# A change to a kernel

A Trainium2 kernel in Tile for eight cores. Each change is traced through the code before it is run; then its result is given, and at the end why.

## The inputs

From the reference program:

~~~python
kernel_name = 'mk_seq_preln_d2_jaxref_r8_156705'
~~~

The reference program's inputs, by name, type and shape, before any split over the cores:

~~~text
L0_attn_x: bfloat16 [2, 512, 512]
L0_attn_Wq: bfloat16 [512, 512]
L0_attn_Wk: bfloat16 [512, 128]
L0_attn_Wv: bfloat16 [512, 128]
L0_attn_Wo: bfloat16 [512, 512]
L0_ffn_w1q: bfloat16 [1376, 128]
L0_ffn_a1: bfloat16 [2, 512]
L0_ffn_b1: bfloat16 [1376, 2]
L0_ffn_w3q: bfloat16 [1376, 128]
L0_ffn_a3: bfloat16 [2, 512]
L0_ffn_b3: bfloat16 [1376, 2]
L0_ffn_w2q: bfloat16 [512, 344]
L0_ffn_a2: bfloat16 [2, 1376]
L0_ffn_b2: bfloat16 [512, 2]
L1_attn_wq: bfloat16 [512, 4096]
L1_attn_wk: bfloat16 [512, 1024]
L1_attn_wv: bfloat16 [512, 1024]
L1_attn_wo: bfloat16 [4096, 512]
L1_ffn_w_gate_up: bfloat16 [2752, 512]
L1_ffn_w_down: bfloat16 [512, 1376]
~~~

## The kernel

This version passes the check below. Parts that the changes do not touch are left out, as marked.

~~~python
import numpy as np
import ml_dtypes
import concourse.bass as bass
from concourse import mybir
A = mybir.AluOpType
AF = mybir.ActivationFunctionType
BF = mybir.dt.bfloat16
F32 = mybir.dt.float32
NPBF = ml_dtypes.bfloat16
ALL8 = ("core_a", "core_b", "hbm")
GROUPS = [list(range(8))]
NEG = -1.0e30
EPS = 1e-5
KO = [0, 512, 896, 1152]
def input_shard_spec():
    return {
        "L0_attn_x": ("core_a", None, None),
        "L1_attn_wq": (None, ALL8),
        "L1_attn_wk": (None, ALL8),
        "L1_attn_wv": (None, ALL8),
        "L1_ffn_w_gate_up": (ALL8, None),
        "L1_ffn_w_down": (ALL8, None),
    }
def _tables():
# ... lines 25 to 29 left out
    HD = 128
# ... lines 31 to 36 left out
    f1 = sc[:, None] * t[None, :]
# ... lines 38 to 58 left out
def kernel(tc, ins, outs):
    nc = tc.nc
    out = outs[0]
    T = _tables()
    d_rope0 = nc.inline_tensor(T["rope0"], name="rope0_tab")
    d_own = nc.inline_tensor(T["own"], name="own_tab")
    d_msk = nc.inline_tensor(T["msk"], name="msk_tab")
# ... lines 66 to 69 left out
    with ExitStack() as es:
        es.enter_context(nc.allow_low_precision(reason="bf16 operands, fp32 accumulation"))
        es.enter_context(nc.allow_non_contiguous_dma(reason="tiny lora factors"))
        P = es.enter_context(tc.sbuf_pool(name="persist", bufs=1))
        W = es.enter_context(tc.sbuf_pool(name="work", bufs=2))
# ... lines 75 to 78 left out
        def pA():
            return psA.tile([128, 512], F32, name="pA")
        def pB():
            return psB.tile([128, 512], F32, name="pB")
        def pC():
            return psC.tile([128, 512], F32, name="pC")
        def pCb():
            return psC.tile([128, 1024], BF, name="pC")
        def pP():
            return psP.tile([128, 512], F32, name="pP")
        def pPb():
            return psP.tile([128, 1024], BF, name="pP")
        pid = nc.partition_id()
        xb = P.tile([128, 4, 512], BF, name="xb", tag="e0")
        xo = P.tile([128, 512], BF, name="xo")
        cst = P.tile([128, 384], BF, name="cst")
        ident, A32, mask1 = cst[:, 0:128], cst[:, 128:256], cst[:, 256:384]
# ... lines 96 to 99 left out
        wkv = P.tile([128, 4, 256], BF, name="wkv")
        nc.sync.dma_start(out=wkv[:, :, 0:128], in_=ins["L0_attn_Wk"].rearrange("(c p) d -> p c d", p=128))
        nc.scalar.dma_start(out=wkv[:, :, 128:256], in_=ins["L0_attn_Wv"].rearrange("(c p) d -> p c d", p=128))
        rope0 = P.tile([128, 4, 32], F32, name="rope0")
        nc.sync.dma_start(out=rope0[:], in_=d_rope0.rearrange("(i p) f -> p i f", p=128))
        wq0 = P.tile([128, 4, 512], BF, name="wq0", tag="e2")
        nc.sync.dma_start(out=wq0[:], in_=ins["L0_attn_Wq"].rearrange("(c p) d -> p c d", p=128))
        ropeo = P.tile([128, 32], F32, name="ropeo")
        nc.gpsimd.dma_start(out=ropeo[:], in_=d_own[bass.ds(pid * 128, 128), :])
        mt0 = P.tile([128, 512], BF, name="mt0")
        maskB = mt0[:, 384:512]
        nc.gpsimd.dma_start(out=maskB, in_=d_msk[bass.ds(pid * 128, 128), :])
        wgu_s = P.tile([128, 3, 512], BF, name="wgu_s", tag="k3")
        wgu = ins["L1_ffn_w_gate_up"]
        nc.sync.dma_start(out=wgu_s[:, 0:2, :], in_=wgu[0:256, :].rearrange("(t p) d -> p t d", p=128))
        nc.sync.dma_start(out=wgu_s[0:88, 2, :], in_=wgu[256:344, :])
        wd_s = P.tile([64, 1376], BF, name="wd_s", tag="k4")
        nc.sync.dma_start(out=wd_s[:], in_=ins["L1_ffn_w_down"][:, :])
        w13 = P.tile([128, 2, 11, 128], BF, name="w13", tag="e5")
        for g, nm in enumerate(("L0_ffn_w1q", "L0_ffn_w3q")):
            nc.sync.dma_start(out=w13[:, g, 0:10, :], in_=ins[nm][0:1280, :].rearrange("(t p) d -> p t d", p=128))
            nc.sync.dma_start(out=w13[0:96, g, 10, :], in_=ins[nm][1280:1376, :])
        w2s = P.tile([128, 4, 344], BF, name="w2s")
# ... lines 123 to 126 left out
        wo0 = P.tile([128, 4, 512], BF, name="wo0", tag="e3")
# ... lines 128 to 130 left out
        a13 = P.tile([4, 512], BF, name="a13")
        for g, (na, nb) in enumerate((("L0_ffn_a1", "L0_ffn_b1"), ("L0_ffn_a3", "L0_ffn_b3"))):
            nc.sync.dma_start(out=a13[2 * g : 2 * g + 2, :], in_=ins[na][:, :])
        a2s = P.tile([2, 1376], BF, name="a2s")
        b2t = P.tile([128, 512], BF, name="b2t")
# ... lines 136 to 138 left out
        wq1 = P.tile([128, 4, 512], BF, name="wq1")
        nc.sync.dma_start(out=wq1[:], in_=ins["L1_attn_wq"].rearrange("(c p) d -> p c d", p=128))
        wkv1 = P.tile([128, 4, 256], BF, name="wkv1")
        nc.sync.dma_start(out=wkv1[:, :, 0:128], in_=ins["L1_attn_wk"].rearrange("(c p) d -> p c d", p=128))
        nc.sync.dma_start(out=wkv1[:, :, 128:256], in_=ins["L1_attn_wv"].rearrange("(c p) d -> p c d", p=128))
        cs1 = P.tile([128, 2, 512], BF, name="cs1")
        nc.sync.dma_start(out=cs1[:], in_=d_cs1.rearrange("p (c t) -> p c t", c=2))
        wo1t = P.tile([128, 32, 512], BF, name="wo1t")
        wov = ins["L1_attn_wo"].rearrange("(h p) n -> p h n", p=128)
        def wo1(hd):
            return wo1t[:, hd, :]
        half = P.tile([128, 4], F32, name="half")
        nc.vector.memset(half[:], -0.5)
        Kp = P.tile([128, 4, 8, 32], BF, name="Kp", tag="k0")
        nc.vector.memset(Kp[:], 0.0)
        nc.vector.memset(Kp[:, :, :, 16:17], -1.0)
        Qp = P.tile([128, 2, 4, 4, 32], BF, name="Qp", tag="k1")
        nc.vector.memset(Qp[:], 0.0)
        mp = P.tile([128, 2, 4, 128], BF, name="mp", tag="k2")
        nc.gpsimd.memset(mp[:], 0.0)
        Va = P.tile([128, 4, 8, 17], BF, name="Va")
        nc.gpsimd.memset(Va[:, :, :, 16:17], 1.0)
        nc.gpsimd.memset(mt0[:, 0:384], 0.0)
        mt1 = P.tile([128, 512], BF, name="mt1")
        Va1 = P.tile([128, 2, 4, 128], BF, name="Va1")
        def layernorm(src, dst):
            st = W.tile([128, 6], F32, name="st", bufs=4)
            mv = W.tile([128, 2], F32, name="mv", bufs=4)
            rs = W.tile([128, 1], F32, name="rs", bufs=4)
            nc.vector.bn_stats(out=st[:], in_=src)
            nc.vector.bn_aggr(out=mv[:], in_=st[:])
            nc.vector.tensor_scalar(rs[:], mv[:, 1:2], EPS, None, op0=A.add)
            nc.gpsimd.tensor_tensor(rs[:], rs[:], half[:, 0:1], op=A.pow)
            nc.vector.tensor_scalar(dst, src, mv[:, 0:1], rs[:], op0=A.subtract, op1=A.mult)
        def transpose4(src, dst, eng):
            pt = pCb()
            for c in range(4):
                nc.tensor.transpose(pt[:, c * 128 : (c + 1) * 128], src[:, c * 128 : (c + 1) * 128], ident)
            pv = pt[:, 0:512].rearrange("p (c t) -> p c t", c=4)
            if eng == "v":
                nc.vector.tensor_copy(dst, pv)
            else:
                nc.scalar.copy(dst, pv)
        def warm(n, lhsT, rhs):
            wf = psP.tile([128, 512], F32, name="pP")
            for _ in range(n):
                nc.tensor.matmul(wf[:], lhsT=lhsT, rhs=rhs, start=True, stop=True)
        zt = P.tile([128, 512], BF, name="zt", tag="e4")
        nc.vector.memset(zt[:], 0.0)
        warm(18, zt[:, 0:128], zt[:])
        xT = P.tile([128, 4, 512], BF, name="xT", tag="e1")
        xoT = P.tile([128, 4, 128], BF, name="xoT")
        KT = [P.tile([128, 512], BF, name=f"KT{g}") for g in range(2)]
        QT = [P.tile([128, 4, 4, 32], BF, name=f"QT{g}") for g in range(2)]
        QTa = [P.tile([128, 4, 4, 32], BF, name=f"QTa{g}") for g in range(2)]
        mv0 = P.tile([128, 4, 2], F32, name="mv0")
        rs0 = P.tile([128, 4], F32, name="rs0")
        for i2 in range(2):
            for i in (2 * i2, 2 * i2 + 1):
                st = W.tile([128, 6], F32, name="st", bufs=4)
# ... lines 199 to 203 left out
        for i2 in range(2):
            kv = pA()
            for ii in range(2):
                i = 2 * i2 + ii
                xn = W.tile([128, 512], BF, name="xn", tag="xn", bufs=5)
                nc.vector.tensor_scalar(xn[:], xb[:, i, :], mv0[:, i, 0:1], rs0[:, i : i + 1], op0=A.subtract, op1=A.mult)
                transpose4(xn, xT[:, :, i * 128 : (i + 1) * 128], "s")
                for c in range(4):
                    nc.tensor.matmul(kv[:, ii * 256 : ii * 256 + 256], lhsT=xT[:, c, i * 128 : (i + 1) * 128], rhs=wkv[:, c, :], start=(c == 0), stop=(c == 3))
            kvv = kv[:].rearrange("p (i v k d) -> p i v k d", i=2, v=2, k=8)
            t1 = W.tile([128, 512], F32, name="rt1", tag="f32", bufs=4)
            t2 = W.tile([128, 512], F32, name="rt2", tag="f32", bufs=4)
# ... lines 216 to 234 left out
        t1 = W.tile([128, 512], F32, name="rt1", tag="f32", bufs=4)
        t2 = W.tile([128, 512], F32, name="rt2", tag="f32", bufs=4)
# ... lines 237 to 240 left out
        for g in range(2):
            qd = Qp[:, g].rearrange("p h s d -> p s h d")
            w1 = t1v[:, 16 * g : 16 * g + 16, :].rearrange("p (s h) d -> p s h d", h=4)
            w2 = t2v[:, 16 * g : 16 * g + 16, :].rearrange("p (s h) d -> p s h d", h=4)
            nc.vector.tensor_tensor(qd[..., 0:8], w1[..., 0:8], w2[..., 8:16], op=A.add)
            nc.vector.tensor_tensor(qd[..., 8:16], w1[..., 8:16], w2[..., 0:8], op=A.add)
        b13 = P.tile([128, 2, 1376], BF, name="b13", tag="e0")
        nc.gpsimd.memset(b13[:], 0.0)
        for g, nb in enumerate(("L0_ffn_b1", "L0_ffn_b3")):
            nc.sync.dma_start(out=b13[2 * g : 2 * g + 2, g, :], in_=ins[nb].rearrange("f c -> c f"))
        u4 = P.tile([128, 128], BF, name="u4")
        u2 = P.tile([128, 128], BF, name="u2")
        nc.gpsimd.memset(u4[:], 0.0)
        nc.gpsimd.memset(u2[:], 0.0)
        nc.gpsimd.memset(mt1[:, 0:384], 0.0)
        nc.gpsimd.tensor_copy(mt1[:, 384:512], mask1)
        for g in range(2):
            pt = pCb()
# ... lines 259 to 262 left out
            for h in range(4):
                nc.tensor.transpose(pq[:, h * 128 : (h + 1) * 128], Qp[:, g, h, :, :], ident)
            nc.vector.tensor_copy(
                QT[g][:].rearrange("p i h r -> p h i r"),
                pq[:, 0:512].rearrange("p (h i r) -> p h i r", h=4, i=4),
            )
        def gather(dst, src, pattern):
            with tc.collective(replica_groups=GROUPS, shared_outs=[dst], sems=1) as cc:
                (recv,) = cc.sems
                n = cc.remote_dma_broadcast_einops(dst, src, remote_sem=recv, repeat=pattern)
                cc.wait_inc(recv, n, acquire=[dst])
        cn = P.tile([128, 4, 8, 16], BF, name="cn")
        for g in range(2):
            for i in range(4):
                N = (i + 1) * 128
                for s in range(4):
                    sp = pA()
                    nc.tensor.matmul(sp[:, 0:N], lhsT=QT[g][32 * s : 32 * s + 32, i, :, :], rhs=KT[g][32 * s : 32 * s + 32, 0:N], start=True, stop=True)
                    scr = W.tile([128, 512], BF, name="scr")
                    nc.vector.tensor_tensor_reduce(
                        out=scr[:, 0:N], in0=sp[:, 0:N], in1=mt0[:, 512 - N : 512], scale=1.0, scalar=-3.0e38,
                        op0=A.add, op1=A.max, accum_out=mp[:, g, i, 32 * s + 16 : 32 * s + 17],
                    )
# ... lines 286 to 291 left out
        pre1 = P.tile([128, 4, 344], BF, name="pre1")
        for c2 in range(2):
            pw = pPb()
            for cc in range(2):
                c = c2 * 2 + cc
                for t, M in enumerate((128, 128, 88)):
                    o = cc * 344 + t * 128
                    nc.tensor.transpose(pw[:, o : o + M], wgu_s[0:M, t, c * 128 : (c + 1) * 128], ident[0:M, 0:M])
            nc.scalar.copy(pre1[:, 2 * c2 : 2 * c2 + 2, :], pw[:, 0:688].rearrange("p (c f) -> p c f", c=2))
        pre1d = P.tile([128, 11, 64], BF, name="pre1d")
        nc.gpsimd.memset(pre1d[:, 10, :], 0.0)
        pw = pPb()
        for it in range(11):
            M = min(128, 1376 - it * 128)
            nc.tensor.transpose(pw[0:M, it * 64 : it * 64 + 64], wd_s[:, it * 128 : it * 128 + M], ident[0:64, 0:64])
        nc.scalar.mul(pre1d[:, 0:10, :], pw[:, 0:640].rearrange("p (c f) -> p c f", f=64), 0.5)
        nc.scalar.mul(pre1d[0:96, 10, :], pw[0:96, 640:704], 0.5)
        Wgu1 = P.tile([128, 4, 2752], BF, name="Wgu1")
        Wd1 = P.tile([128, 11, 512], BF, name="Wd1")
        with tc.collective(replica_groups=GROUPS, shared_outs=[Wgu1[:], Wd1[:]], sems=2) as cc:
            r1, r2 = cc.sems
            n1 = cc.remote_dma_broadcast_einops(Wgu1[:], pre1[:], remote_sem=r1, repeat="R p c f -> S p c (R f)")
            n2 = cc.remote_dma_broadcast_einops(Wd1[:], pre1d[:], remote_sem=r2, repeat="R p c f -> S p c (R f)")
            cc.wait_inc(r1, n1, acquire=[Wgu1[:]])
            cc.wait_inc(r2, n2, acquire=[Wd1[:]])
        w1T = P.tile([128, 2, 1376], BF, name="w1T")
        for g in range(2):
            for lo, hi in ((0, 8), (8, 11)):
                pw = pPb()
                for it in range(lo, hi):
                    M = min(128, 1376 - it * 128)
                    nc.tensor.transpose(pw[:, (it - lo) * 128 : (it - lo) * 128 + M], w13[0:M, g, it, :], ident[0:M, 0:M])
                n = min(hi * 128, 1376) - lo * 128
                nc.scalar.copy(w1T[:, g, lo * 128 : lo * 128 + n], pw[:, 0:n])
        w2T = P.tile([128, 3, 512], BF, name="w2T")
        pw = pPb()
        for t in range(2):
            for k in range(4):
                nc.tensor.transpose(pw[:, t * 512 + k * 128 : t * 512 + k * 128 + 128], w2s[:, k, t * 128 : t * 128 + 128], ident)
        nc.scalar.mul(w2T[:, 0:2, :], pw[:].rearrange("p (t n) -> p t n", t=2), 0.5)
        pw = pPb()
        for k in range(4):
            nc.tensor.transpose(pw[0:88, k * 128 : k * 128 + 128], w2s[:, k, 256:344], ident)
        for c in range(4):
            nc.tensor.transpose(pw[:, 512 + 4 * c : 516 + 4 * c], a13[:, c * 128 : c * 128 + 128], ident[0:4, 0:4])
        for q in range(4):
            for t, M in enumerate((128, 128, 88)):
                o = 528 + (q * 3 + t) * 2
                nc.tensor.transpose(pw[0:M, o : o + 2], a2s[:, q * 344 + t * 128 : q * 344 + t * 128 + M], ident[0:2, 0:2])
        nc.scalar.mul(w2T[0:88, 2, :], pw[0:88, 0:512], 0.5)
        aT = P.tile([128, 4, 4], BF, name="aT")
        nc.vector.tensor_copy(aT[:], pw[:, 512:528].rearrange("p (c f) -> p c f", c=4))
        a2T = P.tile([128, 4, 3, 2], BF, name="a2T")
# ... lines 345 to 349 left out
        for g in range(2):
            PTs = []
            for s in range(4):
                PT = W.tile([128, 1280], BF, name="PT0", tag="PT", bufs=4)
                PTs.append(PT)
            for kt in range(4):
                N = 512 - 128 * kt
# ... lines 357 to 370 left out
            rec = W.tile([128, 4, 4, 1], F32, name="rec0")
# ... lines 372 to 377 left out
        cT = P.tile([128, 4, 4, 32], BF, name="cT")
        nc.vector.tensor_copy(cT[:].rearrange("p h i r -> p i h r"), pt[:, 0:512].rearrange("p (i h r) -> p i h r", i=4, h=4))
        op = pC()
        for h in range(4):
            nc.tensor.matmul(op[:], lhsT=cT[:, h, :, :], rhs=wo0[:, h, :], start=(h == 0), stop=(h == 3))
        warm(7, wo0[:, 0, 0:128], cT[:])
        x1 = P.tile([128, 512], F32, name="x1")
        nc.vector.tensor_tensor(x1[:], op[:], xo[:], op=A.add)
        def ffn(xin, xout, Wg, Wu, Wd, tag):
            xn = W.tile([128, 512], BF, name="xn", tag="xn", bufs=5)
            layernorm(xin, xn[:])
            xnT = W.tile([128, 4, 128], BF, name="fxT")
            transpose4(xn, xnT[:], "v")
            hT = P.tile([128, 11, 128], BF, name="hT", tag="k4")
            for b0 in range(0, 11, 4):
                tiles = list(range(b0, min(b0 + 4, 11)))
                gp, up = pA(), pB()
                for it in tiles:
                    M = min(128, 1376 - it * 128)
                    o = (it - b0) * 128
                    for (ps, Wm) in ((gp, Wg), (up, Wu)):
                        for c in range(4):
                            nc.tensor.matmul(ps[0:M, o : o + 128], lhsT=Wm[:, c, it * 128 : it * 128 + M], rhs=xnT[:, c, :], start=(c == 0), stop=(c == 3))
                full = [it for it in tiles if it < 10]
                parts = [(128, 0, len(full) * 128, b0)]
                if 10 in tiles:
                    parts.append((96, len(full) * 128, len(full) * 128 + 128, 10))
                for (M, lo, hi, it0) in parts:
                    th = W.tile([128, 512], F32, name="th", tag="f32", bufs=4)
                    nc.scalar.activation(th[0:M, lo:hi], gp[0:M, lo:hi], AF.Tanh, scale=0.5)
                    tg = W.tile([128, 512], F32, name="tg", tag="f32", bufs=4)
                    nc.vector.scalar_tensor_tensor(tg[0:M, lo:hi], th[0:M, lo:hi], 1.0, gp[0:M, lo:hi], op0=A.add, op1=A.mult)
                    hv = hT[0:M, it0 : it0 + (hi - lo) // 128, :].rearrange("p a t -> p (a t)")
                    nc.vector.tensor_tensor(hv, tg[0:M, lo:hi], up[0:M, lo:hi], op=A.mult)
            yp = pC()
            for it in range(11):
                M = min(128, 1376 - it * 128)
                nc.tensor.matmul(yp[:], lhsT=hT[0:M, it, :], rhs=Wd[0:M, it, :], start=(it == 0), stop=(it == 10))
            nc.vector.tensor_tensor(xout, yp[:], xin, op=A.add)
        x2 = P.tile([128, 512], F32, name="x2", tag="k2")
        xn = W.tile([128, 512], BF, name="xn", tag="xn", bufs=5)
        layernorm(x1[:], xn[:])
# ... lines 420 to 422 left out
        xnT = W.tile([128, 4, 128], BF, name="fxT")
# ... lines 424 to 427 left out
        xsT = P.tile([128, 128], BF, name="xsT")
        nc.scalar.copy(xsT[:], px[:, 0:128])
        pu = pC()
        for c in range(4):
            nc.tensor.matmul(pu[0:4, 0:128], lhsT=aT[:, c, :], rhs=xnT[:, c, :], start=(c == 0), stop=(c == 3))
        nc.scalar.mul(u4[0:4, :], pu[0:4, 0:128], 0.5)
        h0 = P.tile([128, 3, 4, 128], BF, name="h0", tag="k3")
        hs = P.tile([128, 3, 128], BF, name="hs")
        for t, M in enumerate((128, 128, 88)):
            gp, up = pA(), pB()
            for q in range(4):
                o = q * 344 + t * 128
                for g, ps in ((0, gp), (1, up)):
                    nc.tensor.matmul(ps[0:M, q * 128 : q * 128 + 128], lhsT=w1T[:, g, o : o + M], rhs=xsT[:], start=True, stop=False)
                    nc.tensor.matmul(ps[0:M, q * 128 : q * 128 + 128], lhsT=b13[:, g, o : o + M], rhs=u4[:], start=False, stop=True)
            th = W.tile([128, 512], F32, name="th", tag="f32", bufs=4)
            nc.scalar.activation(th[0:M, :], gp[0:M, :], AF.Tanh, scale=0.5)
            tg = W.tile([128, 512], F32, name="tg", tag="f32", bufs=4)
            nc.vector.scalar_tensor_tensor(tg[0:M, :], th[0:M, :], 1.0, gp[0:M, :], op0=A.add, op1=A.mult)
            nc.vector.tensor_tensor(h0[0:M, t].rearrange("p q n -> p (q n)"), tg[0:M, :], up[0:M, :], op=A.mult)
            ht = W.tile([128, 2, 128], BF, name="ht")
            nc.vector.tensor_tensor(ht[0:M], h0[0:M, t, 0:2, :], h0[0:M, t, 2:4, :], op=A.add)
            nc.vector.tensor_tensor(hs[0:M, t, :], ht[0:M, 0, :], ht[0:M, 1, :], op=A.add)
        pu = pC()
        for t, M in enumerate((128, 128, 88)):
            for q in range(4):
                nc.tensor.matmul(pu[0:2, 0:128], lhsT=a2T[0:M, q, t, :], rhs=h0[0:M, t, q, :], start=(t == 0 and q == 0), stop=(t == 2 and q == 3))
        nc.scalar.mul(u2[0:2, :], pu[0:2, 0:128], 0.25)
        yp = pC()
        for t, M in enumerate((128, 128, 88)):
            nc.tensor.matmul(yp[:], lhsT=hs[0:M, t, :], rhs=w2T[0:M, t, :], start=(t == 0), stop=False)
        nc.tensor.matmul(yp[:], lhsT=u2[:], rhs=b2t[:], start=False, stop=True)
        nc.vector.tensor_tensor(x2[:], yp[:], x1[:], op=A.add)
        xn = W.tile([128, 512], BF, name="xn", tag="xn", bufs=5)
        layernorm(x2[:], xn[:])
        xs = P.tile([128, 4, 128], BF, name="xs")
        transpose4(xn, xs[:], "v")
        xg = P.tile([128, 16, 8, 32], BF, name="xg", tag="xgfin")
        xsv = xs[:].rearrange("p c (i r) -> p (c i) r", r=32)
        with tc.collective(replica_groups=GROUPS, shared_outs=[xg[:]], sems=1) as cc:
            n = cc.remote_dma_broadcast_einops(xg[:, 0:8], xsv[:, 0:8], remote_sem=cc.sems[0], repeat="R p f r -> S p f R r")
            n += cc.remote_dma_broadcast_einops(xg[:, 8:16], xsv[:, 8:16], remote_sem=cc.sems[0], repeat="R p f r -> S p f R r")
            cc.wait_inc(cc.sems[0], n, acquire=[xg[:]])
        KT1 = P.tile([128, 2, 512], BF, name="KT1", tag="k0")
        QT1t = [P.tile([128, 2, 2, 512], BF, name=f"QT1_{q}", tag=f"e{1 + q}") for q in range(2)]
        QT1 = [QT1t[h // 2][:, h % 2] for h in range(4)]
        def xview(b, c):
            return xg[:, 4 * c : 4 * c + 4, 4 * b : 4 * b + 4, :]
        def proj_rope(wsl, b, dst):
            ps = pA()
            for c in range(4):
                nc.tensor.matmul(ps[:], lhsT=wsl(c), rhs=xview(b, c), start=(c == 0), stop=(c == 3))
            qb = W.tile([128, 512], BF, name="qb", tag="qb", bufs=3)
            nc.scalar.copy(qb[:], ps[:])
            t1 = W.tile([128, 512], BF, name="qt1", bufs=3)
            t2 = W.tile([128, 512], BF, name="qt2", bufs=3)
            nc.gpsimd.tensor_tensor(t1[:], qb[:], cs1[:, 0, :], op=A.mult)
            nc.vector.tensor_tensor(t2[0:64, :], qb[64:128, :], cs1[64:128, 1, :], op=A.mult)
            nc.vector.tensor_tensor(t2[64:128, :], qb[0:64, :], cs1[0:64, 1, :], op=A.mult)
            nc.vector.tensor_tensor(dst, t1[:], t2[:], op=A.add)
        sendt = [P.tile([128, 2, 8, 128], BF, name="send01", tag="e0"), P.tile([128, 2, 8, 128], BF, name="send23", tag="e4")]
        recvt = [P.tile([128, 2, 8, 128], BF, name="recv01", tag="e3"), P.tile([128, 2, 8, 128], BF, name="recv23", tag="e5")]
        send = [sendt[h // 2][:, h % 2] for h in range(4)]
        recv = [recvt[h // 2][:, h % 2] for h in range(4)]
# ... lines 492 to 499 left out
        wop = pP()
        def wo_part(h):
            for c in range(8):
                nc.tensor.matmul(wop[:], lhsT=recv[h][:, c, :], rhs=wo1(4 * c + h), start=(h == 0 and c == 0), stop=(h == 3 and c == 7))
        with tc.collective(replica_groups=GROUPS, shared_outs=recv, sems=4) as cc:
            for h in range(4):
                for b in range(2):
                    proj_rope(lambda c: wq1[:, c, h * 128 : (h + 1) * 128], b, QT1[h][:, b, :])
            for h in range(4):
                for b in range(2):
                    nm = W.tile([128, 4], F32, name="nm", bufs=3)
                    ls = W.tile([128, 4], F32, name="ls", bufs=3)
                    PT = W.tile([128, 4, 512], BF, name="PT1", tag="PT", bufs=4)
                    for qt in range(4):
                        N = (qt + 1) * 128
                        sp = pA()
                        nc.tensor.matmul(sp[:, 0:N], lhsT=QT1[h][:, b, qt * 128 : (qt + 1) * 128], rhs=KT1[:, b, 0:N], start=True, stop=True)
                        sm = W.tile([128, 512], F32, name="sm", tag="f32", bufs=4)
# ... lines 518 to 521 left out
                        pe = W.tile([128, 512], BF, name="pe", tag="xn", bufs=5)
                        nc.scalar.activation(pe[:, 0:N], sm[:, 0:N], AF.Exp, scale=-1.0, bias=nm[:, qt : qt + 1], accum_out=ls[:, qt : qt + 1])
                        pt = psB.tile([128, 1024], BF, name="pB")
# ... lines 525 to 532 left out
                    rc = W.tile([128, 4], BF, name="rc")
# ... lines 534 to 537 left out
                    rbs = W.tile([128, 512], BF, name="rbs", tag="qb", bufs=3)
# ... lines 539 to 548 left out
                n = cc.remote_dma_broadcast_einops(recv[h], send[h], remote_sem=cc.sems[h], rearrange="R p S f -> S p R f")
                cc.wait_inc(cc.sems[h], n, acquire=[recv[h]])
                if h > 0:
                    wo_part(h - 1)
        wo_part(3)
        op = wop
        x3 = P.tile([128, 512], F32, name="x3", tag="k1")
        nc.vector.tensor_tensor(x3[:], op[:], x2[:], op=A.add)
        xf = P.tile([128, 512], BF, name="xf")
        ffn(x3[:], xf[:], Wgu1[:, :, 0:1376], Wgu1[:, :, 1376:2752], Wd1, "f1")
        fin = P.tile([128, 8, 512], BF, name="fin", tag="xgfin")
        gather(fin[:], xf[:], "R p f -> S p R f")
        outv = out[:, :, :].rearrange("b (i j r) d -> i r b j d", i=4, j=4)
        for i in range(4):
            for b in range(2):
                nc.sync.dma_start(out=outv[i, :, b], in_=fin[32 * i : 32 * i + 32, 4 * b : 4 * b + 4, :])
~~~

## The check

Each version is built for the chip and then run in the instruction-level simulator with its race detector on. The run must end, and the outputs must be finite and agree with the reference within bounds. A version can fail by a data race, a semaphore race, a deadlock, NaN or inf, wrong values, a read of memory that it has not written, or a refusal by the build. The simulator fills memory that was never written with NaN and refuses most reads of bytes that still belong to an earlier tile. Tile gives a tile its slot at its first write; tiles of one tag take their slots in the order in which the code first writes them, while other ready work may be reordered; a deadlock over slots is found when the kernel is built.

## Change 1, to the kernel above

~~~diff
--- before.py
+++ after.py
@@ -105,10 +105,24 @@
         wq0 = P.tile([128, 4, 512], BF, name="wq0", tag="e2")
         nc.sync.dma_start(out=wq0[:], in_=ins["L0_attn_Wq"].rearrange("(c p) d -> p c d", p=128))
         ropeo = P.tile([128, 32], F32, name="ropeo")
-        nc.gpsimd.dma_start(out=ropeo[:], in_=d_own[bass.ds(pid * 128, 128), :])
         mt0 = P.tile([128, 512], BF, name="mt0")
         maskB = mt0[:, 384:512]
-        nc.gpsimd.dma_start(out=maskB, in_=d_msk[bass.ds(pid * 128, 128), :])
+        half = P.tile([128, 4], F32, name="half")
+        mp = P.tile([128, 2, 4, 128], BF, name="mp", tag="k2")
+        Va = P.tile([128, 4, 8, 17], BF, name="Va")
+        mt1 = P.tile([128, 512], BF, name="mt1")
+        u4 = P.tile([128, 128], BF, name="u4")
+        u2 = P.tile([128, 128], BF, name="u2")
+        with tc.manual_schedule(engines={nc.gpsimd.engine}):
+            nc.gpsimd.memset(half[:], -0.5)
+            nc.gpsimd.memset(mp[:], 0.0)
+            nc.gpsimd.memset(Va[:, :, :, 16:17], 1.0)
+            nc.gpsimd.memset(mt0[:, 0:384], 0.0)
+            nc.gpsimd.memset(u4[:], 0.0)
+            nc.gpsimd.memset(u2[:], 0.0)
+            nc.gpsimd.memset(mt1[:, 0:384], 0.0)
+            nc.gpsimd.dma_start(out=ropeo[:], in_=d_own[bass.ds(pid * 128, 128), :])
+            nc.gpsimd.dma_start(out=maskB, in_=d_msk[bass.ds(pid * 128, 128), :])
         wgu_s = P.tile([128, 3, 512], BF, name="wgu_s", tag="k3")
         wgu = ins["L1_ffn_w_gate_up"]
         nc.sync.dma_start(out=wgu_s[:, 0:2, :], in_=wgu[0:256, :].rearrange("(t p) d -> p t d", p=128))
@@ -147,19 +161,13 @@
         wov = ins["L1_attn_wo"].rearrange("(h p) n -> p h n", p=128)
         def wo1(hd):
             return wo1t[:, hd, :]
-        half = P.tile([128, 4], F32, name="half")
-        nc.vector.memset(half[:], -0.5)
+        zt = P.tile([128, 512], BF, name="zt", tag="e4")
+        nc.vector.memset(zt[:], 0.0)
         Kp = P.tile([128, 4, 8, 32], BF, name="Kp", tag="k0")
         nc.vector.memset(Kp[:], 0.0)
         nc.vector.memset(Kp[:, :, :, 16:17], -1.0)
         Qp = P.tile([128, 2, 4, 4, 32], BF, name="Qp", tag="k1")
         nc.vector.memset(Qp[:], 0.0)
-        mp = P.tile([128, 2, 4, 128], BF, name="mp", tag="k2")
-        nc.gpsimd.memset(mp[:], 0.0)
-        Va = P.tile([128, 4, 8, 17], BF, name="Va")
-        nc.gpsimd.memset(Va[:, :, :, 16:17], 1.0)
-        nc.gpsimd.memset(mt0[:, 0:384], 0.0)
-        mt1 = P.tile([128, 512], BF, name="mt1")
         Va1 = P.tile([128, 2, 4, 128], BF, name="Va1")
         def layernorm(src, dst):
             st = W.tile([128, 6], F32, name="st", bufs=4)
@@ -183,8 +191,6 @@
             wf = psP.tile([128, 512], F32, name="pP")
             for _ in range(n):
                 nc.tensor.matmul(wf[:], lhsT=lhsT, rhs=rhs, start=True, stop=True)
-        zt = P.tile([128, 512], BF, name="zt", tag="e4")
-        nc.vector.memset(zt[:], 0.0)
         warm(18, zt[:, 0:128], zt[:])
         xT = P.tile([128, 4, 512], BF, name="xT", tag="e1")
         xoT = P.tile([128, 4, 128], BF, name="xoT")
@@ -207,7 +213,7 @@
                 i = 2 * i2 + ii
                 xn = W.tile([128, 512], BF, name="xn", tag="xn", bufs=5)
                 nc.vector.tensor_scalar(xn[:], xb[:, i, :], mv0[:, i, 0:1], rs0[:, i : i + 1], op0=A.subtract, op1=A.mult)
-                transpose4(xn, xT[:, :, i * 128 : (i + 1) * 128], "s")
+                transpose4(xn, xT[:, :, i * 128 : (i + 1) * 128], "s" if ii == 0 else "v")
                 for c in range(4):
                     nc.tensor.matmul(kv[:, ii * 256 : ii * 256 + 256], lhsT=xT[:, c, i * 128 : (i + 1) * 128], rhs=wkv[:, c, :], start=(c == 0), stop=(c == 3))
             kvv = kv[:].rearrange("p (i v k d) -> p i v k d", i=2, v=2, k=8)
@@ -242,17 +248,13 @@
             qd = Qp[:, g].rearrange("p h s d -> p s h d")
             w1 = t1v[:, 16 * g : 16 * g + 16, :].rearrange("p (s h) d -> p s h d", h=4)
             w2 = t2v[:, 16 * g : 16 * g + 16, :].rearrange("p (s h) d -> p s h d", h=4)
-            nc.vector.tensor_tensor(qd[..., 0:8], w1[..., 0:8], w2[..., 8:16], op=A.add)
-            nc.vector.tensor_tensor(qd[..., 8:16], w1[..., 8:16], w2[..., 0:8], op=A.add)
+            eng = nc.vector if g == 0 else nc.gpsimd
+            eng.tensor_tensor(qd[..., 0:8], w1[..., 0:8], w2[..., 8:16], op=A.add)
+            eng.tensor_tensor(qd[..., 8:16], w1[..., 8:16], w2[..., 0:8], op=A.add)
         b13 = P.tile([128, 2, 1376], BF, name="b13", tag="e0")
         nc.gpsimd.memset(b13[:], 0.0)
         for g, nb in enumerate(("L0_ffn_b1", "L0_ffn_b3")):
             nc.sync.dma_start(out=b13[2 * g : 2 * g + 2, g, :], in_=ins[nb].rearrange("f c -> c f"))
-        u4 = P.tile([128, 128], BF, name="u4")
-        u2 = P.tile([128, 128], BF, name="u2")
-        nc.gpsimd.memset(u4[:], 0.0)
-        nc.gpsimd.memset(u2[:], 0.0)
-        nc.gpsimd.memset(mt1[:, 0:384], 0.0)
         nc.gpsimd.tensor_copy(mt1[:, 384:512], mask1)
         for g in range(2):
             pt = pCb()
@@ -262,10 +264,13 @@
             pq = pCb()
             for h in range(4):
                 nc.tensor.transpose(pq[:, h * 128 : (h + 1) * 128], Qp[:, g, h, :, :], ident)
-            nc.vector.tensor_copy(
+            qt_ev = nc.vector.tensor_copy(
                 QT[g][:].rearrange("p i h r -> p h i r"),
                 pq[:, 0:512].rearrange("p (h i r) -> p h i r", h=4, i=4),
             )
+        ident2 = P.tile([128, 128], BF, name="ident2")
+        gate = nc.gpsimd.tensor_copy(ident2[:], ident)
+        tc.add_manual_dep(gate.ins, qt_ev.ins.name, mybir.DependencyInfo(mybir.DependencyClass.Sync, mybir.DependencyReason.DATA), reason="start the weight preparation behind the first layer's q and k")
         def gather(dst, src, pattern):
             with tc.collective(replica_groups=GROUPS, shared_outs=[dst], sems=1) as cc:
                 (recv,) = cc.sems
@@ -276,9 +281,9 @@
             for i in range(4):
                 N = (i + 1) * 128
                 for s in range(4):
-                    sp = pA()
+                    sp = pB() if g == 0 and s % 2 else pA()
                     nc.tensor.matmul(sp[:, 0:N], lhsT=QT[g][32 * s : 32 * s + 32, i, :, :], rhs=KT[g][32 * s : 32 * s + 32, 0:N], start=True, stop=True)
-                    scr = W.tile([128, 512], BF, name="scr")
+                    scr = W.tile([128, 512], BF, name="scr", tag="qb", bufs=3)
                     nc.vector.tensor_tensor_reduce(
                         out=scr[:, 0:N], in0=sp[:, 0:N], in1=mt0[:, 512 - N : 512], scale=1.0, scalar=-3.0e38,
                         op0=A.add, op1=A.max, accum_out=mp[:, g, i, 32 * s + 16 : 32 * s + 17],
@@ -296,23 +301,25 @@
                 c = c2 * 2 + cc
                 for t, M in enumerate((128, 128, 88)):
                     o = cc * 344 + t * 128
-                    nc.tensor.transpose(pw[:, o : o + M], wgu_s[0:M, t, c * 128 : (c + 1) * 128], ident[0:M, 0:M])
+                    nc.tensor.transpose(pw[:, o : o + M], wgu_s[0:M, t, c * 128 : (c + 1) * 128], ident2[0:M, 0:M])
             nc.scalar.copy(pre1[:, 2 * c2 : 2 * c2 + 2, :], pw[:, 0:688].rearrange("p (c f) -> p c f", c=2))
         pre1d = P.tile([128, 11, 64], BF, name="pre1d")
         nc.gpsimd.memset(pre1d[:, 10, :], 0.0)
         pw = pPb()
         for it in range(11):
             M = min(128, 1376 - it * 128)
-            nc.tensor.transpose(pw[0:M, it * 64 : it * 64 + 64], wd_s[:, it * 128 : it * 128 + M], ident[0:64, 0:64])
+            nc.tensor.transpose(pw[0:M, it * 64 : it * 64 + 64], wd_s[:, it * 128 : it * 128 + M], ident2[0:64, 0:64])
         nc.scalar.mul(pre1d[:, 0:10, :], pw[:, 0:640].rearrange("p (c f) -> p c f", f=64), 0.5)
         nc.scalar.mul(pre1d[0:96, 10, :], pw[0:96, 640:704], 0.5)
-        Wgu1 = P.tile([128, 4, 2752], BF, name="Wgu1")
+        Wgu1t = P.tile([128, 4, 2784], BF, name="Wgu1")
+        Wgu1 = Wgu1t
+        nc.gpsimd.memset(Wgu1t[:, :, 2752:2784], 0.0)
         Wd1 = P.tile([128, 11, 512], BF, name="Wd1")
-        with tc.collective(replica_groups=GROUPS, shared_outs=[Wgu1[:], Wd1[:]], sems=2) as cc:
+        with tc.collective(replica_groups=GROUPS, shared_outs=[Wgu1[:, :, 0:2752], Wd1[:]], sems=2) as cc:
             r1, r2 = cc.sems
-            n1 = cc.remote_dma_broadcast_einops(Wgu1[:], pre1[:], remote_sem=r1, repeat="R p c f -> S p c (R f)")
+            n1 = cc.remote_dma_broadcast_einops(Wgu1[:, :, 0:2752], pre1[:], remote_sem=r1, repeat="R p c f -> S p c (R f)")
             n2 = cc.remote_dma_broadcast_einops(Wd1[:], pre1d[:], remote_sem=r2, repeat="R p c f -> S p c (R f)")
-            cc.wait_inc(r1, n1, acquire=[Wgu1[:]])
+            cc.wait_inc(r1, n1, acquire=[Wgu1[:, :, 0:2752]])
             cc.wait_inc(r2, n2, acquire=[Wd1[:]])
         w1T = P.tile([128, 2, 1376], BF, name="w1T")
         for g in range(2):
@@ -320,24 +327,24 @@
                 pw = pPb()
                 for it in range(lo, hi):
                     M = min(128, 1376 - it * 128)
-                    nc.tensor.transpose(pw[:, (it - lo) * 128 : (it - lo) * 128 + M], w13[0:M, g, it, :], ident[0:M, 0:M])
+                    nc.tensor.transpose(pw[:, (it - lo) * 128 : (it - lo) * 128 + M], w13[0:M, g, it, :], ident2[0:M, 0:M])
                 n = min(hi * 128, 1376) - lo * 128
                 nc.scalar.copy(w1T[:, g, lo * 128 : lo * 128 + n], pw[:, 0:n])
         w2T = P.tile([128, 3, 512], BF, name="w2T")
         pw = pPb()
         for t in range(2):
             for k in range(4):
-                nc.tensor.transpose(pw[:, t * 512 + k * 128 : t * 512 + k * 128 + 128], w2s[:, k, t * 128 : t * 128 + 128], ident)
+                nc.tensor.transpose(pw[:, t * 512 + k * 128 : t * 512 + k * 128 + 128], w2s[:, k, t * 128 : t * 128 + 128], ident2)
         nc.scalar.mul(w2T[:, 0:2, :], pw[:].rearrange("p (t n) -> p t n", t=2), 0.5)
         pw = pPb()
         for k in range(4):
-            nc.tensor.transpose(pw[0:88, k * 128 : k * 128 + 128], w2s[:, k, 256:344], ident)
+            nc.tensor.transpose(pw[0:88, k * 128 : k * 128 + 128], w2s[:, k, 256:344], ident2)
         for c in range(4):
-            nc.tensor.transpose(pw[:, 512 + 4 * c : 516 + 4 * c], a13[:, c * 128 : c * 128 + 128], ident[0:4, 0:4])
+            nc.tensor.transpose(pw[:, 512 + 4 * c : 516 + 4 * c], a13[:, c * 128 : c * 128 + 128], ident2[0:4, 0:4])
         for q in range(4):
             for t, M in enumerate((128, 128, 88)):
                 o = 528 + (q * 3 + t) * 2
-                nc.tensor.transpose(pw[0:M, o : o + 2], a2s[:, q * 344 + t * 128 : q * 344 + t * 128 + M], ident[0:2, 0:2])
+                nc.tensor.transpose(pw[0:M, o : o + 2], a2s[:, q * 344 + t * 128 : q * 344 + t * 128 + M], ident2[0:2, 0:2])
         nc.scalar.mul(w2T[0:88, 2, :], pw[0:88, 0:512], 0.5)
         aT = P.tile([128, 4, 4], BF, name="aT")
         nc.vector.tensor_copy(aT[:], pw[:, 512:528].rearrange("p (c f) -> p c f", c=4))
@@ -378,45 +385,27 @@
         cT = P.tile([128, 4, 4, 32], BF, name="cT")
         nc.vector.tensor_copy(cT[:].rearrange("p h i r -> p i h r"), pt[:, 0:512].rearrange("p (i h r) -> p i h r", i=4, h=4))
         op = pC()
+        nc.tensor.matmul(op[:], lhsT=ident, rhs=xo[:], start=True, stop=False)
         for h in range(4):
-            nc.tensor.matmul(op[:], lhsT=cT[:, h, :, :], rhs=wo0[:, h, :], start=(h == 0), stop=(h == 3))
+            nc.tensor.matmul(op[:], lhsT=cT[:, h, :, :], rhs=wo0[:, h, :], start=False, stop=(h == 3))
         warm(7, wo0[:, 0, 0:128], cT[:])
-        x1 = P.tile([128, 512], F32, name="x1")
-        nc.vector.tensor_tensor(x1[:], op[:], xo[:], op=A.add)
-        def ffn(xin, xout, Wg, Wu, Wd, tag):
+        def norm_and_split(ps, nm, tag):
+            xs_ = W.tile([128, 512], F32, name="xf32", tag="f32", bufs=4)
+            nc.scalar.copy(xs_[:], ps[:])
+            st = W.tile([128, 6], F32, name="st", bufs=4)
+            mv = W.tile([128, 2], F32, name="mv", bufs=4)
+            rs = W.tile([128, 1], F32, name="rs", bufs=4)
+            nc.vector.bn_stats(out=st[:], in_=ps[:])
+            nc.vector.bn_aggr(out=mv[:], in_=st[:])
+            nc.vector.tensor_scalar(rs[:], mv[:, 1:2], EPS, None, op0=A.add)
+            nc.gpsimd.tensor_tensor(rs[:], rs[:], half[:, 0:1], op=A.pow)
             xn = W.tile([128, 512], BF, name="xn", tag="xn", bufs=5)
-            layernorm(xin, xn[:])
-            xnT = W.tile([128, 4, 128], BF, name="fxT")
-            transpose4(xn, xnT[:], "v")
-            hT = P.tile([128, 11, 128], BF, name="hT", tag="k4")
-            for b0 in range(0, 11, 4):
-                tiles = list(range(b0, min(b0 + 4, 11)))
-                gp, up = pA(), pB()
-                for it in tiles:
-                    M = min(128, 1376 - it * 128)
-                    o = (it - b0) * 128
-                    for (ps, Wm) in ((gp, Wg), (up, Wu)):
-                        for c in range(4):
-                            nc.tensor.matmul(ps[0:M, o : o + 128], lhsT=Wm[:, c, it * 128 : it * 128 + M], rhs=xnT[:, c, :], start=(c == 0), stop=(c == 3))
-                full = [it for it in tiles if it < 10]
-                parts = [(128, 0, len(full) * 128, b0)]
-                if 10 in tiles:
-                    parts.append((96, len(full) * 128, len(full) * 128 + 128, 10))
-                for (M, lo, hi, it0) in parts:
-                    th = W.tile([128, 512], F32, name="th", tag="f32", bufs=4)
-                    nc.scalar.activation(th[0:M, lo:hi], gp[0:M, lo:hi], AF.Tanh, scale=0.5)
-                    tg = W.tile([128, 512], F32, name="tg", tag="f32", bufs=4)
-                    nc.vector.scalar_tensor_tensor(tg[0:M, lo:hi], th[0:M, lo:hi], 1.0, gp[0:M, lo:hi], op0=A.add, op1=A.mult)
-                    hv = hT[0:M, it0 : it0 + (hi - lo) // 128, :].rearrange("p a t -> p (a t)")
-                    nc.vector.tensor_tensor(hv, tg[0:M, lo:hi], up[0:M, lo:hi], op=A.mult)
-            yp = pC()
-            for it in range(11):
-                M = min(128, 1376 - it * 128)
-                nc.tensor.matmul(yp[:], lhsT=hT[0:M, it, :], rhs=Wd[0:M, it, :], start=(it == 0), stop=(it == 10))
-            nc.vector.tensor_tensor(xout, yp[:], xin, op=A.add)
-        x2 = P.tile([128, 512], F32, name="x2", tag="k2")
-        xn = W.tile([128, 512], BF, name="xn", tag="xn", bufs=5)
-        layernorm(x1[:], xn[:])
+            nc.vector.tensor_scalar(xn[:], xs_[:], mv[:, 0:1], rs[:], op0=A.subtract, op1=A.mult)
+            hl = P.tile([128, 2, 512], BF, name=nm, tag=tag)
+            nc.gpsimd.tensor_copy(hl[:, 0, :], xs_[:])
+            nc.gpsimd.tensor_tensor(hl[:, 1, :], xs_[:], hl[:, 0, :], op=A.subtract)
+            return xn, hl
+        xn, hl1 = norm_and_split(op, "hl1", "hla")
         pt = pCb()
         for c in range(4):
             nc.tensor.transpose(pt[:, c * 128 : (c + 1) * 128], xn[:, c * 128 : (c + 1) * 128], ident)
@@ -431,20 +420,27 @@
         for c in range(4):
             nc.tensor.matmul(pu[0:4, 0:128], lhsT=aT[:, c, :], rhs=xnT[:, c, :], start=(c == 0), stop=(c == 3))
         nc.scalar.mul(u4[0:4, :], pu[0:4, 0:128], 0.5)
+        yp = pP()
+        nc.tensor.matmul(yp[:], lhsT=ident, rhs=hl1[:, 0, :], start=True, stop=False)
+        nc.tensor.matmul(yp[:], lhsT=ident, rhs=hl1[:, 1, :], start=False, stop=False)
         h0 = P.tile([128, 3, 4, 128], BF, name="h0", tag="k3")
         hs = P.tile([128, 3, 128], BF, name="hs")
+        def swiglu(gp, up, dst, M, n):
+            th = W.tile([128, 512], BF, name="th", tag="qb", bufs=3)
+            nc.scalar.activation(th[0:M, 0:n], gp[0:M, 0:n], AF.Tanh, scale=0.5)
+            ub = W.tile([128, 512], BF, name="ub", tag="qt1", bufs=3)
+            nc.scalar.copy(ub[0:M, 0:n], up[0:M, 0:n])
+            tg = W.tile([128, 512], BF, name="tg", tag="qt2", bufs=3)
+            nc.vector.scalar_tensor_tensor(tg[0:M, 0:n], th[0:M, 0:n], 1.0, gp[0:M, 0:n], op0=A.add, op1=A.mult)
+            nc.vector.tensor_tensor(dst, tg[0:M, 0:n], ub[0:M, 0:n], op=A.mult)
         for t, M in enumerate((128, 128, 88)):
             gp, up = pA(), pB()
-            for q in range(4):
-                o = q * 344 + t * 128
-                for g, ps in ((0, gp), (1, up)):
+            for g, ps in ((0, gp), (1, up)):
+                for q in range(4):
+                    o = q * 344 + t * 128
                     nc.tensor.matmul(ps[0:M, q * 128 : q * 128 + 128], lhsT=w1T[:, g, o : o + M], rhs=xsT[:], start=True, stop=False)
                     nc.tensor.matmul(ps[0:M, q * 128 : q * 128 + 128], lhsT=b13[:, g, o : o + M], rhs=u4[:], start=False, stop=True)
-            th = W.tile([128, 512], F32, name="th", tag="f32", bufs=4)
-            nc.scalar.activation(th[0:M, :], gp[0:M, :], AF.Tanh, scale=0.5)
-            tg = W.tile([128, 512], F32, name="tg", tag="f32", bufs=4)
-            nc.vector.scalar_tensor_tensor(tg[0:M, :], th[0:M, :], 1.0, gp[0:M, :], op0=A.add, op1=A.mult)
-            nc.vector.tensor_tensor(h0[0:M, t].rearrange("p q n -> p (q n)"), tg[0:M, :], up[0:M, :], op=A.mult)
+            swiglu(gp, up, h0[0:M, t].rearrange("p q n -> p (q n)"), M, 512)
             ht = W.tile([128, 2, 128], BF, name="ht")
             nc.vector.tensor_tensor(ht[0:M], h0[0:M, t, 0:2, :], h0[0:M, t, 2:4, :], op=A.add)
             nc.vector.tensor_tensor(hs[0:M, t, :], ht[0:M, 0, :], ht[0:M, 1, :], op=A.add)
@@ -453,13 +449,10 @@
             for q in range(4):
                 nc.tensor.matmul(pu[0:2, 0:128], lhsT=a2T[0:M, q, t, :], rhs=h0[0:M, t, q, :], start=(t == 0 and q == 0), stop=(t == 2 and q == 3))
         nc.scalar.mul(u2[0:2, :], pu[0:2, 0:128], 0.25)
-        yp = pC()
         for t, M in enumerate((128, 128, 88)):
-            nc.tensor.matmul(yp[:], lhsT=hs[0:M, t, :], rhs=w2T[0:M, t, :], start=(t == 0), stop=False)
+            nc.tensor.matmul(yp[:], lhsT=hs[0:M, t, :], rhs=w2T[0:M, t, :], start=False, stop=False)
         nc.tensor.matmul(yp[:], lhsT=u2[:], rhs=b2t[:], start=False, stop=True)
-        nc.vector.tensor_tensor(x2[:], yp[:], x1[:], op=A.add)
-        xn = W.tile([128, 512], BF, name="xn", tag="xn", bufs=5)
-        layernorm(x2[:], xn[:])
+        xn, hl2 = norm_and_split(yp, "hl2", "hlb")
         xs = P.tile([128, 4, 128], BF, name="xs")
         transpose4(xn, xs[:], "v")
         xg = P.tile([128, 16, 8, 32], BF, name="xg", tag="xgfin")
@@ -468,6 +461,9 @@
             n = cc.remote_dma_broadcast_einops(xg[:, 0:8], xsv[:, 0:8], remote_sem=cc.sems[0], repeat="R p f r -> S p f R r")
             n += cc.remote_dma_broadcast_einops(xg[:, 8:16], xsv[:, 8:16], remote_sem=cc.sems[0], repeat="R p f r -> S p f R r")
             cc.wait_inc(cc.sems[0], n, acquire=[xg[:]])
+        wf = pC()
+        for _ in range(26):
+            nc.tensor.matmul(wf[:, 0:384], lhsT=wo0[:, 0, 0:128], rhs=hs[:], start=True, stop=True)
         KT1 = P.tile([128, 2, 512], BF, name="KT1", tag="k0")
         QT1t = [P.tile([128, 2, 2, 512], BF, name=f"QT1_{q}", tag=f"e{1 + q}") for q in range(2)]
         QT1 = [QT1t[h // 2][:, h % 2] for h in range(4)]
@@ -484,7 +480,7 @@
             nc.gpsimd.tensor_tensor(t1[:], qb[:], cs1[:, 0, :], op=A.mult)
             nc.vector.tensor_tensor(t2[0:64, :], qb[64:128, :], cs1[64:128, 1, :], op=A.mult)
             nc.vector.tensor_tensor(t2[64:128, :], qb[0:64, :], cs1[0:64, 1, :], op=A.mult)
-            nc.vector.tensor_tensor(dst, t1[:], t2[:], op=A.add)
+            nc.gpsimd.tensor_tensor(dst, t1[:], t2[:], op=A.add)
         sendt = [P.tile([128, 2, 8, 128], BF, name="send01", tag="e0"), P.tile([128, 2, 8, 128], BF, name="send23", tag="e4")]
         recvt = [P.tile([128, 2, 8, 128], BF, name="recv01", tag="e3"), P.tile([128, 2, 8, 128], BF, name="recv23", tag="e5")]
         send = [sendt[h // 2][:, h % 2] for h in range(4)]
@@ -499,13 +495,19 @@
             nc.scalar.copy(Va1[:, b], vp[:].rearrange("p (i d) -> p i d", i=4))
         wop = pP()
         def wo_part(h):
+            if h == 0:
+                nc.tensor.matmul(wop[:], lhsT=ident, rhs=hl2[:, 0, :], start=True, stop=False)
+                nc.tensor.matmul(wop[:], lhsT=ident, rhs=hl2[:, 1, :], start=False, stop=False)
             for c in range(8):
-                nc.tensor.matmul(wop[:], lhsT=recv[h][:, c, :], rhs=wo1(4 * c + h), start=(h == 0 and c == 0), stop=(h == 3 and c == 7))
+                nc.tensor.matmul(wop[:], lhsT=recv[h][:, c, :], rhs=wo1(4 * c + h), start=False, stop=(h == 3 and c == 7))
+        def q_proj(h):
+            for b in range(2):
+                proj_rope(lambda c: wq1[:, c, h * 128 : (h + 1) * 128], b, QT1[h][:, b, :])
         with tc.collective(replica_groups=GROUPS, shared_outs=recv, sems=4) as cc:
+            q_proj(0)
             for h in range(4):
-                for b in range(2):
-                    proj_rope(lambda c: wq1[:, c, h * 128 : (h + 1) * 128], b, QT1[h][:, b, :])
-            for h in range(4):
+                if h < 3:
+                    q_proj(h + 1)
                 for b in range(2):
                     nm = W.tile([128, 4], F32, name="nm", bufs=3)
                     ls = W.tile([128, 4], F32, name="ls", bufs=3)
@@ -551,14 +553,42 @@
                 if h > 0:
                     wo_part(h - 1)
         wo_part(3)
-        op = wop
-        x3 = P.tile([128, 512], F32, name="x3", tag="k1")
-        nc.vector.tensor_tensor(x3[:], op[:], x2[:], op=A.add)
-        xf = P.tile([128, 512], BF, name="xf")
-        ffn(x3[:], xf[:], Wgu1[:, :, 0:1376], Wgu1[:, :, 1376:2752], Wd1, "f1")
-        fin = P.tile([128, 8, 512], BF, name="fin", tag="xgfin")
-        gather(fin[:], xf[:], "R p f -> S p R f")
+        wf = pC()
+        for _ in range(20):
+            nc.tensor.matmul(wf[:], lhsT=ident, rhs=send[3][:, 4:8, :], start=True, stop=True)
+        xn, hl3 = norm_and_split(wop, "hl3", "hla")
+        xnT = W.tile([128, 4, 128], BF, name="fxT")
+        transpose4(xn, xnT[:], "v")
+        yps = [pP(), pC()]
+        hT = P.tile([128, 11, 128], BF, name="hT", tag="k4")
+        for b0, nt in ((0, 4), (4, 4), (8, 3)):
+            gp, up = pA(), pB()
+            for (ps, g) in ((gp, 0), (up, 1)):
+                for k in range(nt):
+                    o = g * 1376 + (b0 + k) * 128
+                    for c in range(4):
+                        nc.tensor.matmul(ps[:, k * 128 : k * 128 + 128], lhsT=Wgu1[:, c, o : o + 128], rhs=xnT[:, c, :], start=(c == 0), stop=(c == 3))
+            swiglu(gp, up, hT[:, b0 : b0 + nt, :].rearrange("p a t -> p (a t)"), 128, nt * 128)
+        fint = P.tile([128, 2, 8, 256], BF, name="fin", tag="xgfin")
+        fin = [fint[:, i] for i in range(2)]
+        xf = [P.tile([128, 256], BF, name=f"xf{i}") for i in range(2)]
         outv = out[:, :, :].rearrange("b (i j r) d -> i r b j d", i=4, j=4)
-        for i in range(4):
-            for b in range(2):
-                nc.sync.dma_start(out=outv[i, :, b], in_=fin[32 * i : 32 * i + 32, 4 * b : 4 * b + 4, :])
+        with tc.collective(replica_groups=GROUPS, shared_outs=fin, sems=2) as cc:
+            for i in range(2):
+                yp = yps[i]
+                sl = slice(256 * i, 256 * i + 256)
+                nc.tensor.matmul(yp[:, 0:256], lhsT=ident, rhs=hl3[:, 0, sl], start=True, stop=False)
+                nc.tensor.matmul(yp[:, 0:256], lhsT=ident, rhs=hl3[:, 1, sl], start=False, stop=False)
+                for it in range(11):
+                    M = min(128, 1376 - it * 128)
+                    nc.tensor.matmul(yp[:, 0:256], lhsT=hT[0:M, it, :], rhs=Wd1[0:M, it, sl], start=False, stop=(it == 10))
+                nc.vector.tensor_copy(xf[i][:], yp[:, 0:256])
+                n = cc.remote_dma_broadcast_einops(fin[i], xf[i][:], remote_sem=cc.sems[i], repeat="R p f -> S p R f")
+                cc.wait_inc(cc.sems[i], n, acquire=[fin[i]])
+        k = 0
+        for i in range(2):
+            for q in range(4):
+                for b in range(2):
+                    eng = (nc.sync, nc.scalar)[k % 2]
+                    k += 1
+                    eng.dma_start(out=outv[q, :, b, :, 256 * i : 256 * i + 256], in_=fin[i][32 * q : 32 * q + 32, 4 * b : 4 * b + 4, :])
~~~

### Trace

1. The hunks in order.
 - Gpsimd set-up: `half`, `mp`, `Va`, `mt0`, `u4`, `u2` and `mt1` memsets plus two DMAs move under `tc.manual_schedule`.
 - `zt` (tag e4) moves ahead of `Kp`.
 - `transpose4` alternates "s" and "v".
 - The `Qp` writes of g=1 move to gpsimd.
 - `qt_ev`, `ident2`, `gate` and a manual dependency are new.
 - Scores alternate pA/pB for g=0; `scr` joins tag qb.
 - Weight transposes use `ident2`; `Wgu1` grows to 2784 columns with a zero pad.
 - Residuals enter PSUM by identity matmuls; `norm_and_split` makes `hl1`, `hl2`, `hl3` (tags hla, hlb, hla).
 - `swiglu` uses tags qb, qt1, qt2; the first FFN's `yp` moves to pP.
 - 26 filler matmuls into a pC tile read `wo0` and `hs`.
 - The rope add moves to gpsimd; `q_proj` is interleaved with attention.
 - 20 fillers read `ident` and `send[3]`; the last FFN is rewritten with two halves, two semaphores and stores on two queues.

2. Set-up. `half` is now written by gpsimd, and its printed readers are gpsimd `pow` operations. `mt0[:, 0:384]` and `maskB` (384:512) are disjoint. `u4` and `u2` are zeroed in full before the scalar writes of rows 0:4 and 0:2. The dependencies are recorded on tile accesses, so moving the producers earlier leaves each reader ordered after its writer.

3. Gpsimd on `Qp`. Does gpsimd touch PSUM here? `w1` and `w2` are views of `t1v` and `t2v`, built on `rt1`/`rt2` by lines that are left out; those tiles are W tiles, hence SBUF. For g=1 the slices are 16:32, and the destination `Qp[:, 1]` was zeroed in full first. Legal.

4. `ident2`. The copy `nc.gpsimd.tensor_copy(ident2[:], ident)` writes all 128×128 before any transpose reads it. The manual edge puts `gate` and the last `QT` copy in relation. Could that close a cycle? The `QT` copy depends on `Qp`, `ident` and PSUM, none of which depends on `ident2`. No cycle if the gate waits on the copy; the reverse reading would only order the copy after a short gpsimd operation.

5. `Wgu1` padding. In the last FFN g=1, b0=8, k=2 gives o = 1376 + 1280 = 2656, reading columns 2656:2784. Columns 2656:2752 come from the broadcast and 2752:2784 from the memset, so every column is written. For g=0 the same tile reads 1280:1408, where 1376:1408 belong to the up weights: finite values. They reach `hT` rows 96:128 of tile 10, and the product matmul takes `hT[0:96, 10, :]`. For b0=8, nt=3 the written PSUM columns are 0:384, and `swiglu` reads n=384. This closes.

6. PSUM accumulation. `op` begins with `ident` × `xo` under `start=True`, then four matmuls with `start=False`, the last stopping. `yp` in pP begins with two identity matmuls and stays open while pA, pB and pC tiles are used. Could another `start=True` clear its bits? The Trainium skill's PSUM page says the clearing covers a whole 2 KiB bank on the written quadrants. Live tiles of other pools occupy other banks, and `yp` fills its own. Closed. `wop` likewise starts with the `hl2` identity pair and stops at h=3, c=7.

7. `norm_and_split`. Scalar copies `ps` while vector runs `bn_stats` on the same bank. Is that a collision? Tile orders same-bank accesses of two engines within one tensor. Gpsimd reads only `xs_`, `hl` and the [128,1] SBUF operands. `hl3` takes the hla slot from `hl1`, whose readers precede `hs`; no cycle. `xn` uses `xs_`, fully written by the copy.

8. `swiglu` in the first FFN. At t=2, M=88 and n=512: `th`, `ub` and `tg` are written and read on rows 0:88 only. `scalar_tensor_tensor` has one PSUM input, `gp`; the second product has SBUF inputs only. `h0` and `ht` are accessed on 0:88. `hs` is written by `hs[0:M, t, :]`: rows 0:128 at t=0, rows 0:128 at t=1, rows 0:88 at t=2. The real reader is `lhsT=hs[0:M, t, :]`, which keeps to those rows.

9. The filler after the x gather: `nc.tensor.matmul(wf[:, 0:384], lhsT=wo0[:, 0, 0:128], rhs=hs[:], ...)`. Is all of `hs` written? `hs = P.tile([128, 3, 128], BF, name="hs")` has no tag shared with a printed tile, and no memset covers it. The moving operand is all 128 partitions × 3·128 = 384 columns. Columns 0:256 are complete. Columns 256:384 were written on rows 0:88 only, so rows 88:128, 40 partitions × 128 elements, have no writer. Every printed line naming `hs` is the add in step 8, the M-limited product and this filler; between its creation and its first read no line is left out. The contraction runs over all 128 rows, so `wf[:, 256:384]` would also take the unwritten values. Nothing reads `wf`, yet the operand read itself is of unwritten memory, on all 26 trips and on any schedule.

10. The other filler: `send[3][:, 4:8, :]` is 4·128 = 512 columns, matching `wf`. The writes of `send` are in left-out lines, but the broadcast takes all of `send[h]` as its source, so a complete send tile is already needed there. `wo0` is used in full by the passing product, so its rows are written.

11. Space. Additions: `ident2` 256 B, `Wgu1` 4·32·2 = 256 B, hla and hlb 2048 B each. Removals: `x1` 2048 B and two `scr` slots of 1024 B. The k1 and k2 tiles keep their slots through `Qp` and `mp`, both 2048 B. Two `xf` halves equal the old 1024 B. Growth is about 512 B. `fin` is 2·8·256·2 = 8192 B, equal to `xg`.

12. Interleaving and final stage. `q_proj(h+1)` fills `QT1[h+1]` before its attention pass, with the lambda consumed inside the call; head 0 is projected ahead of the loop. The final halves use separate semaphores, `cc.sems[0]` and `cc.sems[1]`, each with its own `n`. Stores read `fin[i]` after the collective's acquire, on hardware queues, with disjoint column ranges of the output.

13. Weighing. The structural changes close. The certain fault is step 9: a filler matmul that takes `hs[:]` in full although rows 88:128 of its third block have no writer. The simulator has NaN there, but the cause and first event is the read of never-written bytes. The output would not be affected, since `wf` is dead. The forecast is a failure on an uninitialised read at the first of the 26 fillers.

Verdict before the run: it reads memory that it has not written, or goes out of bounds (chance of passing: 8 in 100).

### Result

The version read memory that it had not written, or went out of bounds.

~~~text
concourse.bass_interp.WorkerFailure: Worker process crashed during simulation: 1 (exit code 1), 2 (exit code 1), 3 (exit code 1), 4 (exit code 1), 5 (exit code 1), 6 (exit code 1), 8 (exit code 1)
Worker 1 raised RuntimeError: Attempt to read data for sbuf tensor hs_908 (id: 123) accessed memory that's partially uninitialized
(The other workers' errors are in this exception's `raised`, and on stderr.)
~~~

## Trying a fix

Step 9 found this fault. The message's `hs_908` is the tile `hs`, and "partially uninitialized" fits its third block. A repair can give that block's last 40 rows a writer; zeroing the block first keeps the filler's 384 columns.

~~~diff
--- before.py
+++ after.py
@@ -426,4 +426,5 @@
         h0 = P.tile([128, 3, 4, 128], BF, name="h0", tag="k3")
         hs = P.tile([128, 3, 128], BF, name="hs")
+        nc.gpsimd.memset(hs[:, 2, :], 0.0)
         def swiglu(gp, up, dst, M, n):
             th = W.tile([128, 512], BF, name="th", tag="qb", bufs=3)
~~~

The memset covers all 128 rows of block 2, and the add at t=2 then overwrites rows 0:88, ordered behind it by Tile. Blocks 0 and 1 are already complete, so all 26 fillers read finite values. No space is added, and gpsimd writes only SBUF. The remaining risk lies past the first filler, where no instruction has been shown to run: the interleaved attention, the `hl3` slot and the split final gather. Their printed accounting closes. Chance of passing: 84 in 100.

The patched version passed the check.

The run confirms that giving the third block a full writer ends the failure, and that no other fault that the check reports stood behind it; the patched version was not run on a chip. The memset cures the read of unwritten bytes and keeps the filler at 26 trips of 384 columns. It adds one gpsimd write, which the t=2 add into `hs` must follow. A writer for those rows is not the only repair: narrowing the filler's `rhs` to the first two blocks, with `wf[:, 0:256]` as its output, would also end the read.

## Why change 1 failed

The rule is the check's own: a plain matmul operand's whole range must have been written before it is read, whether or not the product is used. Before the change the product matmul was the reader of `hs`, and its `lhsT=hs[0:M, t, :]` kept to the rows written for each `t`.

By the code, the output on a chip would not change: nothing reads `wf`, and its next sharers of the pC slot begin with `start=True` matmuls or transposes, as far as the lines are printed. Likely only the checker objects. If so, the memset changes nothing that a chip would output: it gives the dead filler written operands, and what changes is that the check is quiet.

The trace in hindsight. The forecast was right, decided by step 9.

Step 4 left the direction of the manual edge open; the patched version's build shows that it closes no cycle. Steps 3 and 10 rested partly on left-out lines (`t1v`, `t2v`, the writes of `send`).

To carry over. When a filler or warm-up matmul borrows an existing tile as operand, compare its full partition and column range with what the tile's writers cover, especially where a last block is written on fewer partitions, even if the result is never read.
